# A change to a kernel

A Trainium2 kernel in raw Bass. Each change is traced through the code before it is run; then its result is given, and at the end why.

## The inputs

The reference program's inputs, by name, type and shape:

~~~text
x: float32 [8, 512, 512]
ctx_1024: float32 [8, 512, 512]
mask_1x1xSxS2_ik0: int32 [1, 1, 512, 512]
L0_xattn_wq: float32 [512, 512]
L0_xattn_wk: float32 [512, 64]
L0_xattn_wv: float32 [512, 64]
L0_xattn_wo: float32 [512, 512]
L0_ffn_Wr: float32 [512, 8]
L0_ffn_Wg: float32 [8, 512, 256]
L0_ffn_Wu: float32 [8, 512, 256]
L0_ffn_Wd: float32 [8, 256, 512]
L0_ffn_Sg: float32 [512, 512]
L0_ffn_Su: float32 [512, 512]
L0_ffn_Sd: float32 [512, 512]
L0_ffn_expert_bias: float32 [8]
~~~

## The kernel

This version passes the check below. Parts that the changes do not touch are left out, as marked.

~~~python
import math
from contextlib import ExitStack
import numpy as np
import concourse.bass as bass
from concourse import mybir
F32, F32R, I32, U32 = mybir.dt.float32, mybir.dt.float32r, mybir.dt.int32, mybir.dt.uint32
ALU = mybir.AluOpType
ACT = mybir.ActivationFunctionType
P = 128
B, L, D = 8, 512, 512
TOKENS = B * L
TILES = TOKENS // P
TT = L // P
DC = D // P
H, KVH, DK = 16, 2, 32
REP = H // KVH
KV = KVH * DK
GH = P // DK
HG = H // GH
RING = GH + 2
E, F, FS = 8, 256, 512
FC = F // P
CW = 2 * F + D // FC
VISITS = TOKENS * 2 // P + E
SLOTS = E * TOKENS + (VISITS + 1) * P
NO_TOKEN = 1 << 20
EPS = 1e-5
MASKED = 2.0 ** 100
HUGE = 3.0e38
def alone(eng, passed):
    eng.sem_inc(passed, 1)
def tables(nc):
# ... lines 33 to 41 left out
    def constant(name, array):
        return nc.inline_tensor(array.astype(np.float32), name=name).ap()
    return dict(
        ident=constant("c_ident", np.eye(P)),
        pick=constant("c_pick", pick),
        ones=constant("c_ones", np.ones((P, P))),
        tri=constant("c_tri", np.triu(np.ones((P, P)), 1)),
        columns=constant("c_columns", np.concatenate([np.arange(P)[:, None], np.tile(np.arange(E), (P, 1))], 1)),
# ... lines 50 to 52 left out
def attention_phase(nc, k, x_rows, ctx_rows, mask, wq, wk, wv, wo, x2_rows):
    with ExitStack() as ctx:
        def sb(name, shape, dt=F32):
            return ctx.enter_context(nc.sbuf_tensor("a_" + name, shape, dt))
        ident = sb("ident", [P, P])
# ... lines 58 to 71 left out
        xT_hi, xT_lo = sb("xT_hi", [P, 2, D], F32R), sb("xT_lo", [P, 2, D], F32R)
# ... lines 73 to 91 left out
        psum = ctx.enter_context(nc.psum_tensor("a_psum", [P, 8, 512], F32))
# ... lines 93 to 99 left out
        s = {n: ctx.enter_context(nc.semaphore("a_" + n)) for n in names.split()}
        x_loaded, ctx_loaded, res_loaded, stored = (
            [ctx.enter_context(nc.semaphore(f"a_{n}{i}")) for i in range(2)] for n in ("x_in", "ctx_in", "x_res", "stored"))
        STATS, XN, XT, Q, KT, WO = ({slot: t for t, slot in enumerate(slots)} for slots in (
            (3, 4, 7, 8), (4, 5, 8, 9), (5, 6, 9, 10), (6, 7, 10, 11), (8, 9, 12, 13), (2, 3, 4, 5)))
        OUT_BANK = 5
        def t_bank(h, c):
            return 2 + (TT * h + c + (h == H - 1)) % 3
        def evacuated_by_act(h, c):
            return c % 2 == 0
        def evacuated(n, act):
            return sum(evacuated_by_act(i // TT, i % TT) == act for i in range(n))
        ET, VT = evacuated(H * TT, True), evacuated(H * TT, False)
        def ring(h):
            return h % GH + (GH * (h // GH % 2) if h % GH < 2 else 0)
# ... lines 115 to 148 left out
        orders = {"start": start, "first": turns(True, False), "middle": turns(False, False), "last": turns(False, True),
                  "end": [("inverse", -1), ("spread", -1)] + [("wo", t) for t in range(TT)]}
        before = {"first": "start", "middle": "middle", "last": "middle", "end": "last"}
# ... lines 152 to 156 left out
        KINDS = {"xT": (TT, 1, "xT_split"), "ctxT": (TT, 1, "ctxT_ready"), "q": (TT, 1, "q_rotated"), "kv": (TT, 1, "kv_read"),
# ... lines 158 to 173 left out
        with nc.Block() as block:
# ... lines 175 to 221 left out
                def inverse_root(b, t):
                    pool.wait_ge(s["moments_ready"], upto(b, "xT", t))
                    nc.gpsimd.tensor_tensor(rstd[:], moments[:, 1:2], half[:], ALU.pow).then_inc(s["rstd_ready"], 1)
# ... lines 225 to 379 left out
                def product(out, left_hi, left_lo, right_hi, right_lo, c):
                    nc.tensor.matmul(out, left_hi, right_hi[:, c], start=(c == 0), stop=False)
                    nc.tensor.matmul(out, left_hi, right_lo[:, c], start=False, stop=False)
                    return nc.tensor.matmul(out, left_lo, right_hi[:, c], start=False, stop=(c == DC - 1))
# ... lines 384 to 532 left out
            def _(dve):
                def moments_of(b, t):
                    n = upto(b, "xT", t)
                    dve.wait_ge(x_loaded[t % 2], b * 32 + (48 + 16 * (t // 2)))
                    nc.vector.bn_stats(stats[:], x_in[:, t % 2]).then_inc(s["stats_ready"], 1)
                    dve.wait_ge(s["stats_ready"], n)
                    alone(dve, s["passed"])
                    wait_count(dve, s["xn_ready"], n - 1)
                    alone(dve, s["passed"])
                    nc.vector.bn_aggr(moments[:], stats[:]).then_inc(s["aggregated"], 1)
                    dve.wait_ge(s["aggregated"], n)
                    nc.vector.tensor_scalar(moments[:, 1:2], moments[:, 1:2], EPS, None, ALU.add).then_inc(s["moments_ready"], 1)
                def normalise(b, t):
                    n = upto(b, "xT", t)
                    dve.wait_ge(s["rstd_ready"], n)
                    wait_count(dve, s["xT_rounded"], n - 1)
                    nc.vector.tensor_scalar(xn[:], x_in[:, t % 2], moments[:, 0:1], rstd[:, 0:1], ALU.subtract, ALU.mult).then_inc(s["xn_ready"], 1)
                def x_low(part, b, t):
                    dve.wait_ge(s["xT_rounded"], upto(b, "xT", t))
                    nc.vector.tensor_tensor(xT_lo[:, t % 2], bank(part, "xT", t), xT_hi[:, t % 2].bitcast(F32), ALU.subtract).then_inc(s["xT_split"], 1)
                def rotate(src, table, t, heads, cos_part, sin_part):
                    halves = src.rearrange("p (h r d) -> p h r d", h=heads, r=2)
                    cos = table[:, t, 0].unsqueeze(1).broadcast_to([P, heads, DK])
# ... lines 556 to 587 left out
                def invert(b, g):
# ... lines 589 to 593 left out
                    dve.wait_ge(s["inverse_rounded"], n)
                    nc.vector.tensor_tensor(inverse_hl[:, :, 1], inverse[:], inverse_hl[:, :, 0].bitcast(F32), ALU.subtract).then_inc(s["inverse_ready"], 1)
                def scale(b, g):
                    n = upto(b, "spread", g)
# ... lines 598 to 606 left out
                def body(part, b, par):
                    if part == "start":
                        dve.wait_ge(s["const_in"], 64)
                        nc.vector.tensor_copy(ident_r[:], ident[:]).then_inc(s["consts_ready"], 1)
                        nc.vector.tensor_copy(pick[:], pick_raw[:]).then_inc(s["consts_ready"], 1)
                        moments_of(b, 0)
                        normalise(b, 0)
                        dve.wait_ge(s["wq_rounded"], 1)
                        nc.vector.tensor_tensor(wq_lo[:], probs[:, 0], wq_hi[:].bitcast(F32), ALU.subtract).then_inc(s["weights_split"], 1)
                        x_low(part, b, 0)
                        moments_of(b, 1)
                        normalise(b, 1)
                        for t in range(TT):
                            projected_kv(part, b, par, t)
                            if t == 0:
                                dve.wait_ge(s["wo_rounded"], 1)
                                nc.vector.tensor_tensor(wo_lo[:], probs[:, 1], wo_hi[:].bitcast(F32), ALU.subtract).then_inc(s["weights_split"], 1)
                                dve.wait_ge(s["mask_in"], 16)
                                nc.vector.tensor_scalar(bias[:], probsT[:, 0].bitcast(I32), 0.0, MASKED, ALU.is_equal, ALU.mult).then_inc(s["bias_ready"], 1)
# ... lines 626 to 672 left out
def shared_phase(nc, k, x2_rows, xn_rows, out_rows, wr, sg, su, sd, expert_bias, wg, wu, wd, pairs, halves, tile_table):
    with ExitStack() as ctx:
        def sb(name, shape, dt=F32):
            return ctx.enter_context(nc.sbuf_tensor("b_" + name, shape, dt))
        def sem(name):
            return ctx.enter_context(nc.semaphore("b_" + name))
        ident, tri, ones = sb("ident", [P, P]), sb("tri", [P, P]), sb("ones", [P, P])
        columns = sb("columns", [P, 1 + E])
        half = sb("half", [P, 1])
        raw = sb("raw", [P, 3, DC, D])
        sg_hi, sg_lo = sb("sg_hi", [P, DC, D], F32R), sb("sg_lo", [P, DC, D], F32R)
        su_hi, su_lo = sb("su_hi", [P, DC, D], F32R), sb("su_lo", [P, DC, D], F32R)
        sd_hi, sd_lo = sb("sd_hi", [P, DC, D], F32R), sb("sd_lo", [P, DC, D], F32R)
        wr_in = sb("wr_in", [P, DC, E])
        router_bias = sb("router_bias", [P, E])
        unused = sb("unused", [P, SLOTS // P, 2], I32)
        x_in, x_res, acc = sb("x_in", [P, 2, D]), sb("x_res", [P, 2, D]), sb("acc", [P, 2, D])
        stats, moments, rstd = sb("stats", [P, 6]), sb("moments", [P, 2]), sb("rstd", [P, 2])
        xn = sb("xn", [P, 2, D])
        xT_hi, xT_lo = sb("xT_hi", [P, D], F32R), sb("xT_lo", [P, D], F32R)
        act_half, hidden = sb("act_half", [P, FS]), sb("hidden", [P, FS])
        hT_hi, hT_lo = sb("hT_hi", [P, FS], F32R), sb("hT_lo", [P, FS], F32R)
        w_raw, w_hi, w_lo = sb("w_raw", [P, 2, CW]), sb("w_hi", [P, 2, CW], F32R), sb("w_lo", [P, 2, CW], F32R)
        logits, best, best_at, best_f = sb("logits", [P, E]), sb("best", [P, E]), sb("best_at", [P, E], U32), sb("best_f", [P, 2])
        chosen, picked, counted = sb("chosen", [P, 2, E]), sb("picked", [P, E]), sb("counted", [P, E])
        junk = sb("junk", [P, 2, E])
        gap, e_gap, gate_sum, gates, place = sb("gap", [P, 1]), sb("e_gap", [P, 1]), sb("gate_sum", [P, 1]), sb("gates", [P, 2]), sb("place", [P, 2])
        token = sb("token", [P, 1])
        slot_f, slot, pair = sb("slot_f", [P, 2]), sb("slot", [P, 2, 2], I32), sb("pair", [P, 2, 2, 2], I32)
        counts_i, n_tiles, ends, table_f, table = sb("counts_i", [P, 2, E], I32), sb("n_tiles", [P, E]), sb("ends", [P, 2, E]), sb("table_f", [P, 4]), sb("table", [P, 2], I32)
        before = sb("before", [P, 2, E])
        psum = ctx.enter_context(nc.psum_tensor("b_psum", [P, 8, 512], F32))
        XT, GATE, UP, DOWN, HT, LOGITS, RANK = 0, 1, 2, 3, 5, 6, 7
        names = "const_in consts_ready half_ready raw_in0 raw_in1 raw_in2 wr_in rounded split slots_clear clear_ready bias_in "
        names += "x_used res_used moments_ready rstd_ready xn_ready xT_filled xT_rounded xT_split gate_filled up_filled "
        names += "squashed gated hidden_ready hT_filled hT_rounded hT_split down_filled acc_ready logits_filled "
        names += "logits_ready picked_ready rank_filled gap_ready e_gap_ready pair_ready w_used w_ready w_stored table_ready table_out counts_filled "
        names += "vec_step pool_step passed pair_used"
        s = {n: sem(n) for n in names.split()}
        x_loaded, res_loaded, xn_stored, acc_stored, w_loaded, scattered = (
            [sem(f"{n}{i}") for i in range(2)] for n in ("x_in", "x_res", "xn_stored", "acc_stored", "w_in", "scattered"))
        def pipeline(eng, step):
            step(0, 0, True, False)
            with eng.Fori(0, (TILES - 2) // 2) as i:
                step(2 * i + 1, 1, False, False)
                step(2 * i + 2, 0, False, False)
            step(TILES - 1, 1, False, True)
        with nc.Block() as block:
            @block.sync
            def _(sp):
                for dst, src in ((ident, k["ident"]), (tri, k["tri"]), (ones, k["ones"]), (columns, k["columns"])):
                    sp.dma_start(dst[:], src).then_inc(s["const_in"], 16)
                for i in range(2):
                    sp.sem_inc(xn_stored[i], 16)
                    sp.sem_inc(acc_stored[i], 16)
                def load_x(n, q):
                    sp.wait_ge(s["x_used"], n + 1)
                    sp.dma_start(x_in[:, q], x2_rows[n % TILES]).then_inc(x_loaded[q], 16)
                load_x(0, 0)
                sp.dma_start(raw[:, 0], sg.rearrange("(c p) n -> p c n", p=P)).then_inc(s["raw_in0"], 16)
                sp.dma_start(raw[:, 1], su.rearrange("(c p) n -> p c n", p=P)).then_inc(s["raw_in1"], 16)
                load_x(1, 1)
                sp.dma_start(raw[:, 2], sd.rearrange("(c p) n -> p c n", p=P)).then_inc(s["raw_in2"], 16)
                sp.dma_start(wr_in[:], wr.rearrange("(c p) n -> p c n", p=P)).then_inc(s["wr_in"], 16)
                sp.dma_start(router_bias[:], expert_bias.rearrange("(a e) -> a e", a=1).broadcast_to([P, E])).then_inc(s["bias_in"], 16)
                sp.wait_ge(s["clear_ready"], 2)
                sp.dma_start(pairs.rearrange("(p s) w -> p s w", p=P), unused[:]).then_inc(s["slots_clear"], 16)
                wd_quarters = wd.rearrange("e f d -> e (f d)").rearrange("e (p c d) -> e c p d", p=P, c=DC)
                def load_w(n, q):
                    sp.wait_ge(s["w_used"], n + 1)
                    sp.dma_start(w_raw[:, q, 0:F], wg.rearrange("e (c p) f -> (e c) p f", p=P)[n]).then_inc(w_loaded[q], 16)
                    sp.dma_start(w_raw[:, q, F:2 * F], wu.rearrange("e (c p) f -> (e c) p f", p=P)[n]).then_inc(w_loaded[q], 16)
                    sp.dma_start(w_raw[:, q, 2 * F:CW], wd_quarters[n // DC, n % DC]).then_inc(w_loaded[q], 16)
                def step(n, q, first, last):
                    if not last:
                        load_x(n + 2, q)
                    load_w(n, q)
                    sp.wait_ge(s["res_used"], n + 1)
                    sp.dma_start(x_res[:, q], x2_rows[n]).then_inc(res_loaded[q], 16)
                    sp.wait_ge(s["xn_ready"], n + 1)
                    sp.dma_start(xn_rows[n], xn[:, q]).then_inc(xn_stored[q], 16)
                    sp.wait_ge(s["w_ready"], n + 1)
                    sp.dma_start(halves[n, 0], w_hi[:, q].bitcast(F32)).then_inc(s["w_stored"], 16)
                    sp.dma_start(halves[n, 1], w_lo[:, q].bitcast(F32)).then_inc(s["w_stored"], 16)
                    sp.wait_ge(s["w_stored"], n * 32 + 32)
                    if not first:
                        sp.wait_ge(s["acc_ready"], n)
                        sp.dma_start(out_rows[n - 1], acc[:, 1 - q]).then_inc(acc_stored[1 - q], 16)
                pipeline(sp, step)
                sp.wait_ge(s["acc_ready"], TILES)
                sp.dma_start(out_rows[TILES - 1], acc[:, 1]).then_inc(acc_stored[1], 16)
                sp.wait_ge(s["table_ready"], 1)
                sp.dma_start(tile_table.rearrange("(p w) -> p w", w=2), table[:]).then_inc(s["table_out"], 16)
                sp.wait_ge(s["table_out"], 16)
                sp.wait_ge(x_loaded[0], 8 * TILES + 16)
                for i in range(2):
                    sp.wait_ge(xn_stored[i], 8 * TILES + 16)
                    sp.wait_ge(acc_stored[i], 8 * TILES + 16)
            @block.gpsimd
            def _(pool):
                pool.sem_inc(s["w_used"], 2)
                pool.sem_inc(s["pair_used"], 2)
                nc.gpsimd.memset(half[:], -0.5).then_inc(s["half_ready"], 1)
                nc.gpsimd.memset(unused[:, :, 0], NO_TOKEN).then_inc(s["clear_ready"], 1)
                nc.gpsimd.memset(unused[:, :, 1], 0).then_inc(s["clear_ready"], 1)
                pool.wait_ge(s["half_ready"], 1)
                def inverse_root(n, q):
                    pool.wait_ge(s["moments_ready"], n + 1)
                    nc.gpsimd.tensor_tensor(rstd[:, q:q + 1], moments[:, 1:2], half[:], ALU.pow).then_inc(s["rstd_ready"], 1)
                def scatter(n, q):
                    pool.wait_ge(s["pair_ready"], n + 1)
                    alone(pool, s["passed"])
                    for j in range(2):
                        pool.indirect_dma_start(out=pairs, out_offset=bass.IndirectOffsetOnAxis(ap=slot[:, q, j:j + 1], axis=0),
                                                in_=pair[:, q, j], in_offset=None).then_inc(scattered[q], 16)
                    pool.wait_ge(scattered[q], (n - q) * 16 + 32)
                    pool.sem_inc(s["pair_used"], 1)
                def step(n, q, first, last):
                    if first:
                        inverse_root(0, 0)
                    if not last:
                        inverse_root(n + 1, 1 - q)
                    pool.wait_ge(w_loaded[q], (n - q) * 24 + 48)
                    alone(pool, s["passed"])
                    nc.gpsimd.tensor_copy(w_hi[:, q], w_raw[:, q]).then_inc(s["pool_step"], 1)
                    pool.wait_ge(s["pool_step"], n + 1)
                    nc.gpsimd.tensor_tensor(w_lo[:, q], w_raw[:, q], w_hi[:, q].bitcast(F32), ALU.subtract).then_inc(s["w_ready"], 1)
                    pool.wait_ge(s["w_ready"], n + 1)
                    pool.sem_inc(s["w_used"], 1)
                    if first:
                        pool.wait_ge(s["slots_clear"], 16)
                    else:
                        scatter(n - 1, 1 - q)
                pipeline(pool, step)
                scatter(TILES - 1, 1)
                for i in range(2):
                    pool.wait_ge(scattered[i], 16 * TILES)
            @block.scalar
            def _(act):
                def x_high(n):
                    act.wait_ge(s["xT_filled"], n + 1)
                    nc.scalar.activation(xT_hi[:], psum[:, XT], ACT.Copy).then_inc(s["xT_rounded"], 1)
                def round_weights(hi, at):
                    act.wait_ge(s[f"raw_in{at}"], 16)
                    nc.scalar.activation(hi[:], raw[:, at], ACT.Copy).then_inc(s["rounded"], 1)
                def hidden_high(n):
                    act.wait_ge(s["hT_filled"], n + 1)
                    nc.scalar.activation(hT_hi[:], psum[:, HT], ACT.Copy).then_inc(s["hT_rounded"], 1)
                def route(n):
                    act.wait_ge(s["gap_ready"], n + 1)
                    nc.scalar.activation(e_gap[:], gap[:], ACT.Exp).then_inc(s["e_gap_ready"], 1)
                def step(n, q, first, last):
                    if first:
                        round_weights(sg_hi, 0)
                        x_high(0)
                        round_weights(su_hi, 1)
                        round_weights(sd_hi, 2)
                    else:
                        hidden_high(n - 1)
                    act.wait_ge(s["gate_filled"], n + 1)
                    nc.scalar.activation(act_half[:], psum[:, GATE], ACT.Tanh, scale=0.5).then_inc(s["squashed"], 1)
                    if not last:
                        x_high(n + 1)
                    route(n)
                pipeline(act, step)
                hidden_high(TILES - 1)
            @block.tensor
            def _(pe):
                pe.wait_ge(s["consts_ready"], 1)
                def x_transposes(n, q):
                    pe.wait_ge(s["xn_ready"], n + 1)
                    for c in range(DC):
                        last = nc.tensor.transpose(psum[:, XT, P * c:P * (c + 1)], xn[:, q, P * c:P * (c + 1)], ident[:])
                    last.then_inc(s["xT_filled"], 1)
                def product(out, left_hi, left_lo, right_hi, right_lo):
                    for c in range(DC):
                        lh, ll = (t[:, P * c:P * (c + 1)] for t in (left_hi, left_lo))
                        nc.tensor.matmul(out, lh, right_hi[:, c], start=(c == 0), stop=False)
                        nc.tensor.matmul(out, lh, right_lo[:, c], start=False, stop=False)
                        last = nc.tensor.matmul(out, ll, right_hi[:, c], start=False, stop=(c == DC - 1))
                    return last
                def down(n, q):
                    pe.wait_ge(s["hT_rounded"], n + 1)
                    pe.wait_ge(s["hT_split"], n + 1)
                    pe.wait_ge(s["res_used"], n + 1)
                    product(psum[:, DOWN + q], hT_hi, hT_lo, sd_hi, sd_lo).then_inc(s["down_filled"], 1)
                def rank(n):
                    pe.wait_ge(s["picked_ready"], n + 1)
                    nc.tensor.matmul(psum[:, RANK, 0:E], tri[:], picked[:], start=True, stop=False)
                    nc.tensor.matmul(psum[:, RANK, 0:E], ones[:], counted[:], start=False, stop=True).then_inc(s["rank_filled"], 1)
                def step(n, q, first, last):
                    if first:
                        x_transposes(0, 0)
                        pe.wait_ge(s["split"], 1)
                    else:
                        rank(n - 1)
                    pe.wait_ge(s["xT_rounded"], n + 1)
                    pe.wait_ge(s["xT_split"], n + 1)
                    product(psum[:, GATE], xT_hi, xT_lo, sg_hi, sg_lo).then_inc(s["gate_filled"], 1)
                    if first:
                        pe.wait_ge(s["split"], 3)
                        pe.wait_ge(s["wr_in"], 16)
                    product(psum[:, UP], xT_hi, xT_lo, su_hi, su_lo).then_inc(s["up_filled"], 1)
                    for c in range(DC):
                        for i, x in enumerate((xT_hi, xT_lo)):
                            mm = nc.tensor.matmul(psum[:, LOGITS, 0:E], x[:, P * c:P * (c + 1)].bitcast(F32), wr_in[:, c], start=(c == 0 and i == 0), stop=(c == DC - 1 and i == 1))
                    mm.then_inc(s["logits_filled"], 1)
                    if not last:
                        x_transposes(n + 1, 1 - q)
                    if not first:
                        down(n - 1, 1 - q)
                    pe.wait_ge(s["hidden_ready"], n + 1)
                    for c in range(DC):
                        mm = nc.tensor.transpose(psum[:, HT, P * c:P * (c + 1)], hidden[:, P * c:P * (c + 1)], ident[:])
                    mm.then_inc(s["hT_filled"], 1)
                pipeline(pe, step)
                rank(TILES - 1)
                down(TILES - 1, 1)
                pe.wait_ge(s["pair_ready"], TILES)
                nc.tensor.matmul(psum[:, RANK, 0:E], ones[:], counted[:], start=True, stop=True).then_inc(s["counts_filled"], 1)
            @block.vector
            def _(dve):
                dve.sem_inc(s["x_used"], 2)
                dve.sem_inc(s["res_used"], 2)
                dve.wait_ge(s["const_in"], 64)
                dve.wait_ge(s["bias_in"], 16)
                count = [0]
                base = [0]
                def then(ins):
                    count[0] += 1
                    ins.then_inc(s["vec_step"], 1)
                    dve.wait_ge(s["vec_step"], base[0] + count[0])
                nc.vector.memset(counted[:], 0.0)
                then(nc.vector.tensor_copy(token[:], columns[:, 0:1]))
                nc.vector.memset(best_f[:], 0.0).then_inc(s["consts_ready"], 1)
                def normalise(n, q):
                    dve.wait_ge(x_loaded[q], per_slot(n, q))
                    then(nc.vector.bn_stats(stats[:], x_in[:, q]))
                    alone(dve, s["passed"])
                    then(nc.vector.bn_aggr(moments[:], stats[:]))
                    nc.vector.tensor_scalar(moments[:, 1:2], moments[:, 1:2], EPS, None, ALU.add).then_inc(s["moments_ready"], 1)
                    dve.wait_ge(s["rstd_ready"], n + 1)
                    dve.wait_ge(xn_stored[q], per_slot(n, q))
                    nc.vector.tensor_scalar(xn[:, q], x_in[:, q], moments[:, 0:1], rstd[:, q:q + 1], ALU.subtract, ALU.mult).then_inc(s["xn_ready"], 1)
                    dve.wait_ge(s["xn_ready"], n + 1)
                    dve.sem_inc(s["x_used"], 1)
                def split_weights(lo, hi, at):
                    dve.wait_ge(s["rounded"], at + 1)
                    nc.vector.tensor_tensor(lo[:], raw[:, at], hi[:].bitcast(F32), ALU.subtract).then_inc(s["split"], 1)
                def per_slot(n, q):
                    return (n - q) * 8 + 16
                def x_low(n):
                    dve.wait_ge(s["xT_rounded"], n + 1)
                    nc.vector.tensor_tensor(xT_lo[:], psum[:, XT], xT_hi[:].bitcast(F32), ALU.subtract).then_inc(s["xT_split"], 1)
                def hidden_low(n):
                    dve.wait_ge(s["hT_rounded"], n + 1)
                    nc.vector.tensor_tensor(hT_lo[:], psum[:, HT], hT_hi[:].bitcast(F32), ALU.subtract).then_inc(s["hT_split"], 1)
                def add(n, q):
                    dve.wait_ge(s["down_filled"], n + 1)
                    dve.wait_ge(res_loaded[q], per_slot(n, q))
                    dve.wait_ge(acc_stored[q], per_slot(n, q))
                    nc.vector.tensor_tensor(acc[:, q], psum[:, DOWN + q], x_res[:, q], ALU.add).then_inc(s["acc_ready"], 1)
                    dve.wait_ge(s["acc_ready"], n + 1)
                    dve.sem_inc(s["res_used"], 1)
                def choose(n):
                    dve.wait_ge(s["logits_filled"], n + 1)
                    then(nc.vector.tensor_tensor(logits[:], psum[:, LOGITS, 0:E], router_bias[:], ALU.add))
                    alone(dve, s["passed"])
                    then(nc.vector.max(best[:], logits[:]))
                    nc.vector.tensor_tensor(gap[:], best[:, 1:2], best[:, 0:1], ALU.subtract).then_inc(s["gap_ready"], 1)
                    then(nc.vector.max_index(best_at[:], best[:], logits[:]))
                    then(nc.vector.tensor_copy(best_f[:], best_at[:, 0:2]))
                    nc.vector.tensor_scalar(chosen[:, 0], columns[:, 1:1 + E], best_f[:, 0:1], None, ALU.is_equal)
                    then(nc.vector.tensor_scalar(chosen[:, 1], columns[:, 1:1 + E], best_f[:, 1:2], None, ALU.is_equal))
                    nc.vector.tensor_tensor(picked[:], chosen[:, 0], chosen[:, 1], ALU.add).then_inc(s["picked_ready"], 1)
                def assign(n, q):
# ... lines 949 to 955 left out
                    then(nc.vector.scalar_tensor_tensor(slot_f[:], best_f[:], float(TOKENS), place[:], ALU.mult, ALU.add))
                    dve.wait_ge(s["pair_used"], n + 1)
                    nc.vector.tensor_copy(slot[:, q], slot_f[:])
                    nc.vector.tensor_copy(pair[:, q, :, 0], token[:].broadcast_to([P, 2]))
                    nc.vector.tensor_copy(pair[:, q, :, 1].bitcast(F32), gates[:])
                    then(nc.vector.tensor_tensor(counted[:], counted[:], picked[:], ALU.add))
                    nc.vector.tensor_scalar(token[:], token[:], float(P), None, ALU.add).then_inc(s["pair_ready"], 1)
                    dve.wait_ge(s["pair_ready"], n + 1)
                def step(n, q, first, last):
                    if first:
                        normalise(0, 0)
                        split_weights(sg_lo, sg_hi, 0)
                        x_low(0)
                        split_weights(su_lo, su_hi, 1)
                        normalise(1, 1)
                        split_weights(sd_lo, sd_hi, 2)
                    else:
                        hidden_low(n - 1)
                        if not last:
                            normalise(n + 1, 1 - q)
                    dve.wait_ge(s["squashed"], n + 1)
                    then(nc.vector.scalar_tensor_tensor(act_half[:], act_half[:], 1.0, psum[:, GATE], ALU.add, ALU.mult))
                    if not first:
                        assign(n - 1, 1 - q)
                    dve.wait_ge(s["up_filled"], n + 1)
                    nc.vector.scalar_tensor_tensor(hidden[:], act_half[:], 0.5, psum[:, UP], ALU.mult, ALU.mult).then_inc(s["hidden_ready"], 1)
                    if not last:
                        x_low(n + 1)
                    choose(n)
                    if not first:
                        add(n - 1, 1 - q)
                step(0, 0, True, False)
                start = count[0]
                with dve.Fori(0, (TILES - 2) // 2) as i:
                    base[0], count[0] = i * ROUTE_STEPS + start, 0
                    step(2 * i + 1, 1, False, False)
                    step(2 * i + 2, 0, False, False)
                    assert count[0] == ROUTE_STEPS, count[0]
# ... lines 994 to 1016 left out
def experts_phase(nc, k, xn_rows, out, halves, pairs, tile_table):
    with ExitStack() as ctx:
        def sb(name, shape, dt=F32):
            return ctx.enter_context(nc.sbuf_tensor("e_" + name, shape, dt))
        def sem(name):
            return ctx.enter_context(nc.semaphore("e_" + name))
        CHUNKS = E * DC
        w_hi, w_lo = sb("w_hi", [P, CHUNKS, CW], F32R), sb("w_lo", [P, CHUNKS, CW], F32R)
        ident = sb("ident", [P, P])
# ... lines 1026 to 1029 left out
        xT_hi, xT_lo = sb("xT_hi", [P, D], F32R), sb("xT_lo", [P, D], F32R)
# ... lines 1031 to 1033 left out
        psum = ctx.enter_context(nc.psum_tensor("e_psum", [P, 8, 512], F32))
        XT, GATE_UP, HT, DOWN = 0, 1, 3, 4
# ... lines 1036 to 1038 left out
        x_in = [sem(f"x_in{i}") for i in range(2)]
        def pipeline(eng, step):
            step(0, 0, True, False)
            with eng.Fori(0, (VISITS - 2) // 2) as i:
                step(2 * i + 1, 1, False, False)
                step(2 * i + 2, 0, False, False)
            step(VISITS - 1, 1, False, True)
        def per_slot(n, q):
            return (n - q) * 8 + 16
        with nc.Block() as block:
            @block.sync
            def _(sp):
                sp.dma_start(ident[:], k["ident"]).then_inc(s["const_in"], 16)
                sp.dma_start(table[:], tile_table.rearrange("(a n) -> a n", a=1)).then_inc(s["table_in"], 16)
                sp.wait_ge(s["table_in"], 16)
                for e in range(E):
                    for i, w in enumerate((w_hi, w_lo)):
                        sp.dma_start(w[:, DC * e:DC * (e + 1)].bitcast(F32), halves[DC * e:DC * (e + 1), i].rearrange("c p n -> p c n")).then_inc(s["w_in"], 16)
                    with sp.Fori(VISITS // E * e, VISITS // E * (e + 1) + (e == E - 1)) as n:
                        row = sp.value_load(table[0:1, bass.ds(2 * n + 1, 1)], min_val=0, max_val=SLOTS - P)
                        sp.dma_start(pairs_sb[:, bass.ds(n, 1)], pairs[bass.ds(row, P)].unsqueeze(1)).then_inc(s["pair_in"], 16)
                        sp.wait_ge(s["pair_in"], 16 * n + 16)
                        alone(sp, s["passed"])
                    sp.wait_ge(s["w_in"], 32 * (e + 1))
            @block.gpsimd
            def _(pool):
                pool.wait_ge(s["cleared"], 1)
                def fetch(n, q):
                    pool.wait_ge(s["pair_in"], 16 * n + 16)
                    alone(pool, s["passed"])
                    pool.wait_ge(s["x_used"], n + 1)
                    alone(pool, s["passed"])
                    nc.gpsimd.tensor_copy(take[:, q:q + 1], pairs_sb[:, bass.ds(n, 1), 0]).then_inc(s["take_ready"], 1)
                    pool.wait_ge(s["take_ready"], n + 1)
                    alone(pool, s["passed"])
                    pool.indirect_dma_start(out=x[:, q], out_offset=None, in_=xn_rows, in_offset=bass.IndirectOffsetOnAxis(ap=take[:, q:q + 1], axis=0),
                                            bounds_check=TOKENS - 1, oob_is_err=False).then_inc(x_in[q], 16)
                def give(n, q):
                    pool.wait_ge(s["y_ready"], n + 2)
                    alone(pool, s["passed"])
                    pool.indirect_dma_start(out=out, out_offset=bass.IndirectOffsetOnAxis(ap=current[:, q, 0:1], axis=0), in_=y[:], in_offset=None,
                                            bounds_check=TOKENS - 1, oob_is_err=False, compute_op=ALU.add).then_inc(s["added"], 16)
                    pool.wait_ge(s["added"], 16 * n + 16)
                    pool.sem_inc(s["y_used"], 1)
                    alone(pool, s["passed"])
                def step(n, q, first, last):
                    if first:
                        fetch(0, 0)
                        fetch(1, 1)
                    if not last:
                        fetch(n + 2, q)
                    nc.gpsimd.tensor_copy(current[:, q], pairs_sb[:, bass.ds(n, 1)].rearrange("p a w -> p (a w)")).then_inc(s["current_ready"], 1)
                    if not first:
                        give(n - 1, 1 - q)
                pool.sem_inc(s["y_used"], 1)
                pipeline(pool, step)
                give(VISITS - 1, 1)
                pool.wait_ge(x_in[0], per_slot(VISITS, 0))
            @block.scalar
            def _(act):
                act.sem_inc(s["y_ready"], 1)
                def x_high(n):
                    act.wait_ge(s["xT_filled"], n + 1)
                    nc.scalar.activation(xT_hi[:], psum[:, XT], ACT.Copy).then_inc(s["xT_rounded"], 1)
                def weigh(n, q):
                    act.wait_ge(s["down_filled"], n + 1)
                    act.wait_ge(s["current_ready"], n + 1)
                    act.wait_ge(s["y_used"], n + 1)
                    nc.scalar.activation(y[:], psum[:, DOWN], ACT.Copy, scale=current[:, q, 1:2].bitcast(F32)).then_inc(s["y_ready"], 1)
                def step(n, q, first, last):
                    if first:
                        x_high(0)
                    act.wait_ge(s["gate_filled"], n + 1)
                    nc.scalar.activation(hidden[:], psum[:, GATE_UP, 0:F], ACT.Tanh, scale=0.5).then_inc(s["squashed"], 1)
                    if not first:
                        weigh(n - 1, 1 - q)
                    if not last:
                        x_high(n + 1)
                    act.wait_ge(s["hT_filled"], n + 1)
                    nc.scalar.activation(hT_hi[:], psum[:, HT, 0:F], ACT.Copy).then_inc(s["hT_rounded"], 1)
                pipeline(act, step)
                weigh(VISITS - 1, 1)
            @block.tensor
            def _(pe):
                pe.wait_ge(s["const_in"], 16)
                pe.wait_ge(s["table_in"], 16)
                def x_transposes(n, q):
                    pe.wait_ge(x_in[q], per_slot(n, q))
                    for c in range(DC):
                        last = nc.tensor.transpose(psum[:, XT, P * c:P * (c + 1)], x[:, q, P * c:P * (c + 1)], ident[:])
                    last.then_inc(s["xT_filled"], 1)
                def expert_of(n):
                    return pe.value_load(table[0:1, bass.ds(2 * n, 1)], min_val=0, max_val=E - 1)
                def three(out, lh, ll, rh, rl, start, stop):
                    nc.tensor.matmul(out, lh, rh, start=start, stop=False)
                    nc.tensor.matmul(out, lh, rl, start=False, stop=False)
                    return nc.tensor.matmul(out, ll, rh, start=False, stop=stop)
                def down(n, e):
                    pe.wait_ge(s["hT_rounded"], n + 1)
                    pe.wait_ge(s["hT_split"], n + 1)
                    pe.wait_ge(s["y_ready"], n + 1)
                    for j in range(FC):
                        at = bass.ds(DC * e + FC * j, FC)
                        last = three(psum[:, DOWN], hT_hi[:, P * j:P * (j + 1)], hT_lo[:, P * j:P * (j + 1)],
                                     w_hi[:, at, 2 * F:CW], w_lo[:, at, 2 * F:CW], j == 0, j == FC - 1)
                    last.then_inc(s["down_filled"], 1)
                def step(n, q, first, last):
                    if first:
                        x_transposes(0, 0)
                    e = expert_of(n)
                    pe.wait_ge(s["w_in"], 32 * e + 32)
                    pe.wait_ge(s["xT_rounded"], n + 1)
                    pe.wait_ge(s["xT_split"], n + 1)
                    for c in range(DC):
                        at = bass.ds(DC * e + c, 1)
                        mm = three(psum[:, GATE_UP], xT_hi[:, P * c:P * (c + 1)], xT_lo[:, P * c:P * (c + 1)],
                                   w_hi[:, at, 0:2 * F], w_lo[:, at, 0:2 * F], c == 0, c == DC - 1)
                    mm.then_inc(s["gate_filled"], 1)
                    if not first:
                        down(n - 1, expert_of(n - 1))
                    if not last:
                        x_transposes(n + 1, 1 - q)
                    pe.wait_ge(s["hidden_ready"], n + 1)
                    for j in range(FC):
                        mm = nc.tensor.transpose(psum[:, HT, P * j:P * (j + 1)], hidden[:, j:F:FC], ident[:])
                    mm.then_inc(s["hT_filled"], 1)
                pipeline(pe, step)
                down(VISITS - 1, expert_of(VISITS - 1))
            @block.vector
            def _(dve):
                nc.vector.memset(x[:], 0.0).then_inc(s["cleared"], 1)
                dve.sem_inc(s["x_used"], 2)
                def x_low(n):
                    dve.wait_ge(s["xT_rounded"], n + 1)
                    dve.sem_inc(s["x_used"], 1)
                    nc.vector.tensor_tensor(xT_lo[:], psum[:, XT], xT_hi[:].bitcast(F32), ALU.subtract).then_inc(s["xT_split"], 1)
                def step(n, q, first, last):
                    if first:
                        x_low(0)
                    dve.wait_ge(s["squashed"], n + 1)
                    nc.vector.scalar_tensor_tensor(hidden[:], hidden[:], 1.0, psum[:, GATE_UP, 0:F], ALU.add, ALU.mult).then_inc(s["vec_step"], 1)
                    dve.wait_ge(s["vec_step"], n + 1)
                    nc.vector.scalar_tensor_tensor(hidden[:], hidden[:], 0.5, psum[:, GATE_UP, F:2 * F], ALU.mult, ALU.mult).then_inc(s["hidden_ready"], 1)
                    if not last:
                        x_low(n + 1)
                    dve.wait_ge(s["hT_rounded"], n + 1)
                    nc.vector.tensor_tensor(hT_lo[:], psum[:, HT, 0:F], hT_hi[:].bitcast(F32), ALU.subtract).then_inc(s["hT_split"], 1)
                pipeline(dve, step)
ROUTE_STEPS = 28
def build(nc, x, ctx, mask, wq, wk, wv, wo, wr, wg, wu, wd, sg, su, sd, expert_bias, out):
    def scratch(name, shape, dt=F32):
        return nc.dram_tensor(name, shape, dt, kind="Internal").ap()
    def tiles(rows):
        return rows.rearrange("(t p) d -> t p d", p=P)
# ... lines 1193 to 1200 left out
_INS = ["x", "ctx_1024", "mask_1x1xSxS2_ik0"] + [f"L0_xattn_{n}" for n in ("wq", "wk", "wv", "wo")]
_INS += [f"L0_ffn_{n}" for n in ("Wr", "Wg", "Wu", "Wd", "Sg", "Su", "Sd", "expert_bias")]
def kernel(**inputs):
# ... lines 1204 to 1209 left out
    for name in _INS:
        a = _np.ascontiguousarray(inputs[name])
        arrays[f"in_{name}"] = a
        args.append(nc.dram_tensor(f"in_{name}", a.shape, _mybir.dt.from_np(a.dtype), kind="ExternalInput").ap())
    out = nc.dram_tensor("out_0", (B, L, D), _mybir.dt.float32, kind="ExternalOutput").ap()
# ... lines 1215 to 1217 left out
~~~

## The check

Each version is built for the chip and then run in the instruction-level simulator with its race detector on. The run must end, and the outputs must be finite and agree with the reference within bounds. A version can fail by a data race, a semaphore race, a deadlock, NaN or inf, wrong values, a read of memory that it has not written, or a refusal by the build. The simulator fills memory that was never written with NaN and refuses most reads of bytes that still belong to an earlier tile.

## Change 1, to the kernel above

~~~diff
--- before.py
+++ after.py
@@ -683,13 +683,14 @@
         sg_hi, sg_lo = sb("sg_hi", [P, DC, D], F32R), sb("sg_lo", [P, DC, D], F32R)
         su_hi, su_lo = sb("su_hi", [P, DC, D], F32R), sb("su_lo", [P, DC, D], F32R)
         sd_hi, sd_lo = sb("sd_hi", [P, DC, D], F32R), sb("sd_lo", [P, DC, D], F32R)
-        wr_in = sb("wr_in", [P, DC, E])
+        router = sb("router", [P, DC, E])
         router_bias = sb("router_bias", [P, E])
         unused = sb("unused", [P, SLOTS // P, 2], I32)
         x_in, x_res, acc = sb("x_in", [P, 2, D]), sb("x_res", [P, 2, D]), sb("acc", [P, 2, D])
         stats, moments, rstd = sb("stats", [P, 6]), sb("moments", [P, 2]), sb("rstd", [P, 2])
         xn = sb("xn", [P, 2, D])
         xT_hi, xT_lo = sb("xT_hi", [P, D], F32R), sb("xT_lo", [P, D], F32R)
+        xT = sb("xT", [P, D])
         act_half, hidden = sb("act_half", [P, FS]), sb("hidden", [P, FS])
         hT_hi, hT_lo = sb("hT_hi", [P, FS], F32R), sb("hT_lo", [P, FS], F32R)
         w_raw, w_hi, w_lo = sb("w_raw", [P, 2, CW]), sb("w_hi", [P, 2, CW], F32R), sb("w_lo", [P, 2, CW], F32R)
@@ -703,8 +704,8 @@
         before = sb("before", [P, 2, E])
         psum = ctx.enter_context(nc.psum_tensor("b_psum", [P, 8, 512], F32))
         XT, GATE, UP, DOWN, HT, LOGITS, RANK = 0, 1, 2, 3, 5, 6, 7
-        names = "const_in consts_ready half_ready raw_in0 raw_in1 raw_in2 wr_in rounded split slots_clear clear_ready bias_in "
-        names += "x_used res_used moments_ready rstd_ready xn_ready xT_filled xT_rounded xT_split gate_filled up_filled "
+        names = "const_in ident_in consts_ready half_ready raw_in0 raw_in1 raw_in2 wr_in rounded split slots_clear clear_ready bias_in "
+        names += "x_used res_used moments_ready rstd_ready xn_ready xT_filled xT_copied xT_rounded xT_split gate_filled up_filled "
         names += "squashed gated hidden_ready hT_filled hT_rounded hT_split down_filled acc_ready logits_filled "
         names += "logits_ready picked_ready rank_filled gap_ready e_gap_ready pair_ready w_used w_ready w_stored table_ready table_out counts_filled "
         names += "vec_step pool_step passed pair_used"
@@ -720,8 +721,6 @@
         with nc.Block() as block:
             @block.sync
             def _(sp):
-                for dst, src in ((ident, k["ident"]), (tri, k["tri"]), (ones, k["ones"]), (columns, k["columns"])):
-                    sp.dma_start(dst[:], src).then_inc(s["const_in"], 16)
                 for i in range(2):
                     sp.sem_inc(xn_stored[i], 16)
                     sp.sem_inc(acc_stored[i], 16)
@@ -729,12 +728,15 @@
                     sp.wait_ge(s["x_used"], n + 1)
                     sp.dma_start(x_in[:, q], x2_rows[n % TILES]).then_inc(x_loaded[q], 16)
                 load_x(0, 0)
+                sp.dma_start(ident[:], k["ident"]).then_inc(s["ident_in"], 16)
                 sp.dma_start(raw[:, 0], sg.rearrange("(c p) n -> p c n", p=P)).then_inc(s["raw_in0"], 16)
+                for dst, src in ((tri, k["tri"]), (ones, k["ones"]), (columns, k["columns"])):
+                    sp.dma_start(dst[:], src).then_inc(s["const_in"], 16)
+                sp.dma_start(router[:], wr.rearrange("(c p) n -> p c n", p=P)).then_inc(s["wr_in"], 16)
+                sp.dma_start(router_bias[:], expert_bias.rearrange("(a e) -> a e", a=1).broadcast_to([P, E])).then_inc(s["bias_in"], 16)
                 sp.dma_start(raw[:, 1], su.rearrange("(c p) n -> p c n", p=P)).then_inc(s["raw_in1"], 16)
                 load_x(1, 1)
                 sp.dma_start(raw[:, 2], sd.rearrange("(c p) n -> p c n", p=P)).then_inc(s["raw_in2"], 16)
-                sp.dma_start(wr_in[:], wr.rearrange("(c p) n -> p c n", p=P)).then_inc(s["wr_in"], 16)
-                sp.dma_start(router_bias[:], expert_bias.rearrange("(a e) -> a e", a=1).broadcast_to([P, E])).then_inc(s["bias_in"], 16)
                 sp.wait_ge(s["clear_ready"], 2)
                 sp.dma_start(pairs.rearrange("(p s) w -> p s w", p=P), unused[:]).then_inc(s["slots_clear"], 16)
                 wd_quarters = wd.rearrange("e f d -> e (f d)").rearrange("e (p c d) -> e c p d", p=P, c=DC)
@@ -744,9 +746,14 @@
                     sp.dma_start(w_raw[:, q, F:2 * F], wu.rearrange("e (c p) f -> (e c) p f", p=P)[n]).then_inc(w_loaded[q], 16)
                     sp.dma_start(w_raw[:, q, 2 * F:CW], wd_quarters[n // DC, n % DC]).then_inc(w_loaded[q], 16)
                 def step(n, q, first, last):
+                    if first:
+                        load_w(0, 0)
+                    else:
+                        sp.wait_ge(s["w_stored"], n * 32)
+                        alone(sp, s["passed"])
                     if not last:
                         load_x(n + 2, q)
-                    load_w(n, q)
+                        load_w(n + 1, 1 - q)
                     sp.wait_ge(s["res_used"], n + 1)
                     sp.dma_start(x_res[:, q], x2_rows[n]).then_inc(res_loaded[q], 16)
                     sp.wait_ge(s["xn_ready"], n + 1)
@@ -754,7 +761,6 @@
                     sp.wait_ge(s["w_ready"], n + 1)
                     sp.dma_start(halves[n, 0], w_hi[:, q].bitcast(F32)).then_inc(s["w_stored"], 16)
                     sp.dma_start(halves[n, 1], w_lo[:, q].bitcast(F32)).then_inc(s["w_stored"], 16)
-                    sp.wait_ge(s["w_stored"], n * 32 + 32)
                     if not first:
                         sp.wait_ge(s["acc_ready"], n)
                         sp.dma_start(out_rows[n - 1], acc[:, 1 - q]).then_inc(acc_stored[1 - q], 16)
@@ -765,6 +771,7 @@
                 sp.dma_start(tile_table.rearrange("(p w) -> p w", w=2), table[:]).then_inc(s["table_out"], 16)
                 sp.wait_ge(s["table_out"], 16)
                 sp.wait_ge(x_loaded[0], 8 * TILES + 16)
+                sp.wait_ge(s["w_stored"], 32 * TILES)
                 for i in range(2):
                     sp.wait_ge(xn_stored[i], 8 * TILES + 16)
                     sp.wait_ge(acc_stored[i], 8 * TILES + 16)
@@ -779,15 +786,16 @@
                 def inverse_root(n, q):
                     pool.wait_ge(s["moments_ready"], n + 1)
                     nc.gpsimd.tensor_tensor(rstd[:, q:q + 1], moments[:, 1:2], half[:], ALU.pow).then_inc(s["rstd_ready"], 1)
-                def scatter(n, q):
+                def scatter(n, q, first=False):
                     pool.wait_ge(s["pair_ready"], n + 1)
                     alone(pool, s["passed"])
                     for j in range(2):
                         pool.indirect_dma_start(out=pairs, out_offset=bass.IndirectOffsetOnAxis(ap=slot[:, q, j:j + 1], axis=0),
                                                 in_=pair[:, q, j], in_offset=None).then_inc(scattered[q], 16)
-                    pool.wait_ge(scattered[q], (n - q) * 16 + 32)
-                    pool.sem_inc(s["pair_used"], 1)
-                def step(n, q, first, last):
+                    if not first:
+                        pool.wait_ge(scattered[1 - q], (n - 1 - (1 - q)) * 16 + 32)
+                        pool.sem_inc(s["pair_used"], 1)
+                def step(n, q, first=False, last=False):
                     if first:
                         inverse_root(0, 0)
                     if not last:
@@ -799,11 +807,15 @@
                     nc.gpsimd.tensor_tensor(w_lo[:, q], w_raw[:, q], w_hi[:, q].bitcast(F32), ALU.subtract).then_inc(s["w_ready"], 1)
                     pool.wait_ge(s["w_ready"], n + 1)
                     pool.sem_inc(s["w_used"], 1)
-                    if first:
-                        pool.wait_ge(s["slots_clear"], 16)
-                    else:
-                        scatter(n - 1, 1 - q)
-                pipeline(pool, step)
+                step(0, 0, first=True)
+                pool.wait_ge(s["slots_clear"], 16)
+                step(1, 1)
+                scatter(0, 0, first=True)
+                with pool.Fori(0, (TILES - 2) // 2) as i:
+                    step(2 * i + 2, 0)
+                    scatter(2 * i + 1, 1)
+                    step(2 * i + 3, 1)
+                    scatter(2 * i + 2, 0)
                 scatter(TILES - 1, 1)
                 for i in range(2):
                     pool.wait_ge(scattered[i], 16 * TILES)
@@ -811,7 +823,9 @@
             def _(act):
                 def x_high(n):
                     act.wait_ge(s["xT_filled"], n + 1)
-                    nc.scalar.activation(xT_hi[:], psum[:, XT], ACT.Copy).then_inc(s["xT_rounded"], 1)
+                    nc.scalar.activation(xT[:], psum[:, XT], ACT.Copy).then_inc(s["xT_copied"], 1)
+                    act.wait_ge(s["xT_copied"], n + 1)
+                    nc.scalar.activation(xT_hi[:], xT[:], ACT.Copy).then_inc(s["xT_rounded"], 1)
                 def round_weights(hi, at):
                     act.wait_ge(s[f"raw_in{at}"], 16)
                     nc.scalar.activation(hi[:], raw[:, at], ACT.Copy).then_inc(s["rounded"], 1)
@@ -838,9 +852,11 @@
                 hidden_high(TILES - 1)
             @block.tensor
             def _(pe):
-                pe.wait_ge(s["consts_ready"], 1)
+                pe.wait_ge(s["ident_in"], 16)
                 def x_transposes(n, q):
                     pe.wait_ge(s["xn_ready"], n + 1)
+                    if not isinstance(n, int) or n > 0:
+                        pe.wait_ge(s["xT_copied"], n)
                     for c in range(DC):
                         last = nc.tensor.transpose(psum[:, XT, P * c:P * (c + 1)], xn[:, q, P * c:P * (c + 1)], ident[:])
                     last.then_inc(s["xT_filled"], 1)
@@ -870,12 +886,13 @@
                     pe.wait_ge(s["xT_split"], n + 1)
                     product(psum[:, GATE], xT_hi, xT_lo, sg_hi, sg_lo).then_inc(s["gate_filled"], 1)
                     if first:
+                        pe.wait_ge(s["consts_ready"], 1)
                         pe.wait_ge(s["split"], 3)
                         pe.wait_ge(s["wr_in"], 16)
                     product(psum[:, UP], xT_hi, xT_lo, su_hi, su_lo).then_inc(s["up_filled"], 1)
+                    pe.wait_ge(s["xT_copied"], n + 1)
                     for c in range(DC):
-                        for i, x in enumerate((xT_hi, xT_lo)):
-                            mm = nc.tensor.matmul(psum[:, LOGITS, 0:E], x[:, P * c:P * (c + 1)].bitcast(F32), wr_in[:, c], start=(c == 0 and i == 0), stop=(c == DC - 1 and i == 1))
+                        mm = nc.tensor.matmul(psum[:, LOGITS, 0:E], xT[:, P * c:P * (c + 1)], router[:, c], start=(c == 0), stop=(c == DC - 1))
                     mm.then_inc(s["logits_filled"], 1)
                     if not last:
                         x_transposes(n + 1, 1 - q)
@@ -894,23 +911,19 @@
             def _(dve):
                 dve.sem_inc(s["x_used"], 2)
                 dve.sem_inc(s["res_used"], 2)
-                dve.wait_ge(s["const_in"], 64)
-                dve.wait_ge(s["bias_in"], 16)
                 count = [0]
                 base = [0]
                 def then(ins):
                     count[0] += 1
                     ins.then_inc(s["vec_step"], 1)
                     dve.wait_ge(s["vec_step"], base[0] + count[0])
-                nc.vector.memset(counted[:], 0.0)
-                then(nc.vector.tensor_copy(token[:], columns[:, 0:1]))
-                nc.vector.memset(best_f[:], 0.0).then_inc(s["consts_ready"], 1)
-                def normalise(n, q):
+                def moments_of(n, q):
                     dve.wait_ge(x_loaded[q], per_slot(n, q))
                     then(nc.vector.bn_stats(stats[:], x_in[:, q]))
                     alone(dve, s["passed"])
                     then(nc.vector.bn_aggr(moments[:], stats[:]))
                     nc.vector.tensor_scalar(moments[:, 1:2], moments[:, 1:2], EPS, None, ALU.add).then_inc(s["moments_ready"], 1)
+                def normalise(n, q):
                     dve.wait_ge(s["rstd_ready"], n + 1)
                     dve.wait_ge(xn_stored[q], per_slot(n, q))
                     nc.vector.tensor_scalar(xn[:, q], x_in[:, q], moments[:, 0:1], rstd[:, q:q + 1], ALU.subtract, ALU.mult).then_inc(s["xn_ready"], 1)
@@ -923,7 +936,7 @@
                     return (n - q) * 8 + 16
                 def x_low(n):
                     dve.wait_ge(s["xT_rounded"], n + 1)
-                    nc.vector.tensor_tensor(xT_lo[:], psum[:, XT], xT_hi[:].bitcast(F32), ALU.subtract).then_inc(s["xT_split"], 1)
+                    nc.vector.tensor_tensor(xT_lo[:], xT[:], xT_hi[:].bitcast(F32), ALU.subtract).then_inc(s["xT_split"], 1)
                 def hidden_low(n):
                     dve.wait_ge(s["hT_rounded"], n + 1)
                     nc.vector.tensor_tensor(hT_lo[:], psum[:, HT], hT_hi[:].bitcast(F32), ALU.subtract).then_inc(s["hT_split"], 1)
@@ -963,12 +976,19 @@
                     dve.wait_ge(s["pair_ready"], n + 1)
                 def step(n, q, first, last):
                     if first:
+                        moments_of(0, 0)
                         normalise(0, 0)
                         split_weights(sg_lo, sg_hi, 0)
                         x_low(0)
+                        moments_of(1, 1)
                         split_weights(su_lo, su_hi, 1)
                         normalise(1, 1)
                         split_weights(sd_lo, sd_hi, 2)
+                        dve.wait_ge(s["const_in"], 48)
+                        dve.wait_ge(s["bias_in"], 16)
+                        nc.vector.memset(counted[:], 0.0)
+                        then(nc.vector.tensor_copy(token[:], columns[:, 0:1]))
+                        nc.vector.memset(best_f[:], 0.0).then_inc(s["consts_ready"], 1)
                     else:
                         hidden_low(n - 1)
                         if not last:
@@ -984,6 +1004,8 @@
                     choose(n)
                     if not first:
                         add(n - 1, 1 - q)
+                    if not last:
+                        moments_of(n + 2, q)
                 step(0, 0, True, False)
                 start = count[0]
                 with dve.Fori(0, (TILES - 2) // 2) as i:
~~~

### Trace

1. Hunks, in the diff's order.
- Buffers: `wr_in` becomes `router`, same shape; new `xT` [P, D] F32, 2 KiB a partition. New semaphores are `ident_in` and `xT_copied`.
- SP prologue: `ident` gets its own semaphore. `tri`, `ones`, `columns` count 48 on `const_in`. The router and bias loads move earlier.
- SP step: `load_w` runs one tile ahead, and the wait on `w_stored` moves to the top of the next step. A final wait `32 * TILES` is added.
- Pool: `scatter(n)` waits for the previous scatter. The loop is unrolled differently and never passes `last`.
- ACT: bank XT is copied to `xT`, then `xT` is rounded to `xT_hi`.
- PE: waits on `ident_in`, `xT_copied` and a later `consts_ready`; logits come from `xT` and `router`.
- DVE: `moments_of` is split from `normalise` and runs two tiles ahead; constants move into the first step; `x_low` reads `xT`.

2. Who writes the moved constants before their first read? `ident` is read only by PE, which waits `ident_in` 16. DVE waits `const_in` 48, which is three DMAs at 16, the full count. It then copies `token` from `columns` and signals `consts_ready`. PE takes that signal before the UP product, ahead of `rank(0)`, the first reader of `tri` and `ones`. `router` is filled under `wr_in` 16, awaited before the logits. `router_bias` is covered by `bias_in` before `choose(0)`. All have a writer under the right name.

3. Does the first step block? DVE does `moments_of(0)`, Pool `inverse_root(0, 0)`, DVE `normalise(0, 0)`. PE transposes, ACT rounds `sg` and then does `x_high(0)`, and DVE does `x_low(0)` and `moments_of(1, 1)`. Pool has been waiting for `moments_ready` 2 inside `step(0, 0)`, and now gets it. Beside what DVE does before them, `split` 3 needs only ACT's weight roundings, and `consts_ready` needs only SP's loads. PE's wait for `consts_ready` sits after GATE, and nothing DVE does before that signal needs UP. No cycle.

4. Can `moments` be overwritten early? `moments_of(n + 2)` ends DVE step n, after `normalise(n + 1)` waited `rstd_ready` n+2 (Pool's read is done) and then `xn_ready` n+2 (its own read is done). In step 0, `moments_of(1, 1)` follows `normalise(0, 0)`, which has the same waits. `rstd[:, q]` alternates by tile, and Pool writes tile n+2's column only after the `moments_ready` that follows these waits. The orderings hold.

5. Is the data of tile n+2 in `x_in`? SP step n issues `load_x(n + 2, q)` after `x_used` n+3, which is the initial 2 plus `normalise` of 0..n. For n=0 this needs 3, from `normalise(0, 0)`. `moments_of(2, 0)` waits `x_loaded[0]` 32. For a middle tile, n=16, it waits 16*8+16+16 = 160, the tenth load of slot 0. That is correct.

6. Pool's `step(31, 1)` has `last` False, so `inverse_root(32, 0)` waits `moments_ready` 33. Is there a 33rd increment? DVE `step(30)` is inside its loop with `last` False, so it calls `moments_of(32, 0)`. Its load is `x2_rows[32 % 32]`, issued by SP step 30 after `x_used` 33. The slot 0 total is 17 loads, 272, matching `8 * TILES + 16`. The extra `rstd` value has no reader. The suspected hang does not occur.

7. Pool loop: i=0 gives step 2, scatter 1, step 3, scatter 2; i=14 gives step 30, scatter 29, step 31, scatter 30; then scatter 31. Each tile appears once. Waits: scatter(1) needs `scattered[0]` 32; scatter(2) needs `scattered[1]` (2-1-1)*16+32 = 32; scatter(31) needs `scattered[0]` 30*16+32 = 512. Scatter n+1 reuses n-1's semaphore only after scatter n has waited for the full count, so no other increment can meet a wait.

8. Are `slot` and `pair` reused too soon? `assign(n)` waits `pair_used` n+1. `assign(2)` needs 3, given by scatter(1) after scatter(0) has landed. Does that block? `assign(n)` in DVE step n+1 needs scatter(n-1), which needs `assign(n-1)` from DVE step n, while Pool's `step(n)` before it needs `moments_of(n + 1)` from DVE step n-1. Progress is always available. Two tiles' scatters now overlap on `pairs`; the order was already absent between j=0 and j=1, and the Trainium skill's danger is a repeated index. Uniqueness of `place` comes from the running `counted`, but its lines (`assign`) are partly left out.

9. Weights: SP step n waits `w_stored` 32n when exactly stores 0..n-1 have been issued, so the full count means all have landed, as the Trainium skill requires of DMA semaphores. Then `load_w(n + 1, 1 - q)` refills the slot, after `w_used` n+2. Pool rewrites `w_hi[:, 1 - q]` only after that load's `w_loaded`, hence after tile n-1's stores. At tile 2 the wait is 96, two loads of 48. The last load is tile 31, issued in step 30; `halves` closes with 1024.

10. `xT` and bank XT. PE's `x_transposes(n + 1)` waits `xT_copied` n+1, so ACT's read of the bank is over; DVE no longer reads it. ACT's copy of tile n+1 waits `xT_filled` n+2. The readers of the old `xT` are the rounding on ACT itself, the logits (earlier in PE's order, and the skill says matmuls complete in order), and `x_low(n)`, awaited by PE as `xT_split` n+1 before GATE. `xT_hi` and `xT_lo` are covered by the same chain. ACT's own read-after-write has the `xT_copied` wait.

11. Operands: the logits matmul has F32 on both sides with one start and one stop in bank LOGITS. `xT` equals the value that `xT_hi` plus `xT_lo` stood for, so accuracy does not drop.

12. `vec_step`: a loop step has two in `moments_of`, where `normalise` held two before, so the pair still gives `ROUTE_STEPS` = 28. `start` is taken after step 0 and absorbs the moved `token` copy and extra moments. The last step's base is in lines left out; it runs no `moments_of`, just as it ran no `normalise`.

13. Forecast: no fault was found. The riskiest new access is Pool's wait for the 33rd `moments_ready`, closed by `if not last: moments_of(n + 2, q)` in DVE step 30. Next is the refill of `w_hi`, closed by `sp.wait_ge(s["w_stored"], n * 32)`. The remaining doubt is the overlap of scatters from two tiles. A pass is expected.

Verdict before the run: it passes the check (chance of passing: 87 in 100).

### Result

The version passed the check.

## Why change 1 passed

A near version failed with a data race:

~~~text
PsumBankConflict: PSUM bank conflict (core 0): DVE READ(b_psum) and the earlier Activation READ(b_psum) both use PSUM bank 0, partitions 0-31, and nothing orders them: the earlier instruction is Activation instruction #1061 and engine DVE is only synchronized with Activation instructions through #1060.
Prior Instruction I-9131 : ACT Activation out=[dt.float32@b_xT_set:[[512, 128], [1, 512]]] in=[dt.float32@b_psum_set:[[4096, 128], [1, 512]], 0, 1, 0] func=ActivationFunctionType.Copy  update:S[b_xT_copied]++1
[cut]
~~~

From that version to this one:

~~~diff
--- before.py
+++ after.py
@@ -751,4 +751,5 @@
                     else:
                         sp.wait_ge(s["w_stored"], n * 32)
+                        alone(sp, s["passed"])
                     if not last:
                         load_x(n + 2, q)
@@ -823,6 +824,7 @@
                 def x_high(n):
                     act.wait_ge(s["xT_filled"], n + 1)
-                    nc.scalar.activation(xT_hi[:], psum[:, XT], ACT.Copy).then_inc(s["xT_rounded"], 1)
                     nc.scalar.activation(xT[:], psum[:, XT], ACT.Copy).then_inc(s["xT_copied"], 1)
+                    act.wait_ge(s["xT_copied"], n + 1)
+                    nc.scalar.activation(xT_hi[:], xT[:], ACT.Copy).then_inc(s["xT_rounded"], 1)
                 def round_weights(hi, at):
                     act.wait_ge(s[f"raw_in{at}"], 16)
@@ -935,5 +937,5 @@
                 def x_low(n):
                     dve.wait_ge(s["xT_rounded"], n + 1)
-                    nc.vector.tensor_tensor(xT_lo[:], psum[:, XT], xT_hi[:].bitcast(F32), ALU.subtract).then_inc(s["xT_split"], 1)
+                    nc.vector.tensor_tensor(xT_lo[:], xT[:], xT_hi[:].bitcast(F32), ALU.subtract).then_inc(s["xT_split"], 1)
                 def hidden_low(n):
                     dve.wait_ge(s["hT_rounded"], n + 1)
~~~

The place most easily broken is PSUM bank `XT` (bank 0), now that `xT` holds a copy of it. In the near version `x_high` read the bank twice on ACT: first into `xT_hi`, raising `xT_rounded`, then into `xT`, raising `xT_copied`. DVE's `x_low` waited only for `xT_rounded`, the earlier read, and then read `psum[:, XT]` itself. The message names the pair: a DVE read and ACT instruction #1061, the copy that updates `b_xT_copied`, with DVE synchronized only through #1060.

The deciding rule is in the message and on the Trainium skill's PSUM page: two engines on one bank and quadrant collide, reads against reads included.

Here the copy comes first, `act.wait_ge(s["xT_copied"], n + 1)` follows, `xT_hi` is rounded from `xT[:]`, and `x_low` subtracts from `xT[:]`. DVE no longer touches the bank, and ACT reads it once. PE refills it only after `pe.wait_ge(s["xT_copied"], n)`.

In the kernel before the change, ACT's single read of the bank raised `xT_rounded` itself, so DVE's wait covered it. The passing run shows no conflict in the simulator; a chip run is not run.

The trace in hindsight. The forecast was right. Step 10 decided it: PE waits for `xT_copied`, "DVE no longer reads it", and ACT's rounding has its own `xT_copied` wait. That closes the near version's conflict, though step 13 ranked other accesses as riskiest.

On recount the values 160, 272, 512, 96 and 1024 and the 33rd `moments_ready` all agree with the code.

Step 8 rested on the partly left-out `assign` for unique slots, and step 12 on the left-out last step for its `vec_step` base. The passing run settles both for the simulator.

To carry over. When a change adds a second read of a PSUM bank on one engine, check that another engine's later access to the same bank and quadrant is ordered after the last of those reads, because reads by two engines collide there too when nothing orders them.
